# A change to a kernel

A Trainium2 kernel in raw Bass. Each change is traced through the code before it is run; then its result is given, and at the end why.

## The inputs

The reference program's inputs, by name, type and shape:

~~~text
x: float32 [16, 128, 256]
ctx_2048: float32 [16, 128, 256]
_lenS2: int32 [16]
mask_BxS2_bk0: bool [16, 128]
g_xattn: float32 [4]
g_ffn: float32 [4]
L0_ffn_w_gate_up: float32 [1408, 256]
L0_ffn_w_down: float32 [256, 704]
L1_xattn_decay: float32 []
L1_xattn_W_in: float32 [256, 256]
L1_xattn_b_in: float32 [256]
L1_xattn_W_out: float32 [256, 256]
L1_xattn_b_out: float32 [256]
L1_xattn_gamma: float32 [256]
L1_xattn_beta: float32 [256]
L1_ffn_factors: float32 [8, 256, 256]
L1_ffn_bias: float32 [256]
L2_ffn_gate_w: float32 [8, 256]
L2_ffn_w1: float32 [8, 128, 256]
L2_ffn_w2: float32 [8, 256, 128]
L2_ffn_w3: float32 [8, 128, 256]
L2_ffn_sw1: float32 [128, 256]
L2_ffn_sw2: float32 [256, 128]
L2_ffn_sw3: float32 [128, 256]
L3_xattn_w_q: float32 [256, 256]
L3_xattn_b_q: float32 [256]
L3_xattn_w_k: float32 [256, 256]
L3_xattn_b_k: float32 [256]
L3_xattn_w_v: float32 [256, 256]
L3_xattn_b_v: float32 [256]
L3_xattn_w_k_img: float32 [256, 256]
L3_xattn_b_k_img: float32 [256]
L3_xattn_w_v_img: float32 [256, 256]
L3_xattn_b_v_img: float32 [256]
L3_xattn_w_o: float32 [256, 256]
L3_xattn_b_o: float32 [256]
L3_xattn_g_q: float32 [256]
L3_xattn_g_k: float32 [256]
L3_xattn_g_k_img: float32 [256]
L3_ffn_Wr: float32 [256, 7]
L3_ffn_br: float32 [7]
L3_ffn_gate_bias: float32 [7]
L3_ffn_Wup: float32 [7, 256, 256]
L3_ffn_bup: float32 [7, 256]
L3_ffn_Wgate: float32 [7, 256, 256]
L3_ffn_bgate: float32 [7, 256]
L3_ffn_Wdown: float32 [7, 256, 256]
L3_ffn_bdown: float32 [7, 256]
L3_ffn_Wsu: float32 [256, 256]
L3_ffn_bsu: float32 [256]
L3_ffn_Wsg: float32 [256, 256]
L3_ffn_bsg: float32 [256]
L3_ffn_Wsd: float32 [256, 256]
L3_ffn_bsd: float32 [256]
~~~

## The kernel

This version passes the check below. Parts that the changes do not touch are left out, as marked.

~~~python
from contextlib import ExitStack
import numpy as np
import concourse.bass as bass
# ... lines 4 to 9 stand in the diff
AX = mybir.AxisListType
P = 128
NT = 16
D = 256
H = 16
HD = D // H
HV = 32
# ... lines 17 to 19 left out
E2 = 8
HID = 128
E3 = 7
GT = 4
NG = NT // GT
GN = GT * P
# ... lines 26 to 30 left out
N_BIAS = 5 * D + (E3 + 1) * D
def wait(eng, sem, value):
    if isinstance(value, int) and value <= 0:
        return
    eng.wait_ge(sem, value)
def carry(eng, count):
    eng.sem_inc(count, 1)
def tile_pairs(eng, body, peel=1):
    for i in range(peel):
        body(2 * i, i == 0, False)
# ... lines 41 to 46 stand in the diff
            return ctx.enter_context(nc.sbuf_tensor(name, shape, dt))
        made = {}
        def sem(name):
# ... lines 50 to 59 stand in the diff
        mv2 = sb("mv2", [P, 2, 2])
        mv = sb("mv", [P, NT, 2])
        var_eps = sb("var_eps", [P, 2])
        rstd = sb("rstd", [P, NT])
        ident = sb("ident", [P, P])
        ident_bf = sb("ident_bf", [P, P], BF16)
        causal_bf = sb("causal_bf", [P, P], BF16)
        anti = sb("anti", [P, P])
        lower = sb("lower", [P, 8, 8])
        exp_sel = sb("exp_sel", [3 * E2, E2, P], BF16)
        ones3 = sb("ones3", [35, P], BF16)
# ... lines 71 to 77 stand in the diff
        probs_t = sb("probs_t", [P, 2, 512])
        row_max = sb("row_max", [P, 2, H])
        rsum = sb("rsum", [P, H])
        o_n = sb("o_n", [P, 2, D])
        o_t = sb("o_t", [P, 2, P])
        o_cols = xt[:, :, :, :].rearrange("p s j n -> p (s j n)")
        early = sb("early", [P, 12 * 1024])
        wgu_raw = early[:, 0:11 * D].rearrange("p (o d) -> p o d", o=11)
        wdn_raw = early[:, 11 * D:11 * D + 2 * I0].rearrange("p (o d) -> p o d", o=2)
# ... lines 87 to 93 stand in the diff
        s_dn = mid[:, 2176 + 2 * I0:2176 + 2 * I0 + D]
        w3q = mid[:, 0:2 * D].rearrange("p (j n) -> p j n", j=2)
        w3kv = mid[:, 2 * D:6 * D].rearrange("p (j n) -> p j n", j=2)
        w3o = mid[:, 6 * D:8 * D].rearrange("p (j n) -> p j n", j=2)
        g3q = mid[:, 8 * D:9 * D]
        g3k = mid[:, 9 * D:10 * D]
# ... lines 100 to 106 stand in the diff
        w_out = late[:, 2 * D:4 * D].rearrange("p (j n) -> p j n", j=2)
        b_in = late[0:NT, 4 * D:5 * D]
# ... lines 109 to 115 stand in the diff
        bup3 = sb("bup3", [P, E3 + 1, 2])
        bga3 = sb("bga3", [P, E3 + 1, 2])
        bias_src = sb("bias_src", [P, N_BIAS // P])
        bias_res = sb("bias_res", [P, 2, N_BIAS // P])
        bias_hml = sb("bias_hml", [P, 3, N_BIAS // P], BF16)
        rows_bf = sb("rows_bf", [35, N_BIAS], BF16)
        bias3 = rows_bf[32:35, :]
# ... lines 123 to 128 stand in the diff
        hsc = sb("hsc", [P, 2, 4])
        xq_r = work[:, 0:512].rearrange("p (s d) -> p s d", s=2)
        xq = work[:, 512:768].bitcast(BF16).rearrange("p (s d) -> p s d", s=2)
        xqt = work[:, 768:1024].bitcast(BF16).rearrange("p (s j n) -> p s j n", s=2, j=2)
        gact = work[:, 1024:1024 + 2 * I0].rearrange("p (s n) -> p s n", s=2)
        uact = work[:, 2432:2432 + 2 * I0].rearrange("p (s n) -> p s n", s=2)
        hq = work[:, 3840:3840 + I0].bitcast(BF16).rearrange("p (s n) -> p s n", s=2)
        hqt = work[:, 4544:4544 + 384].bitcast(BF16).rearrange("p (j n) -> p j n", j=6)
        s_bc = work[:, 0:1024].rearrange("p (s n) -> p s n", s=2)
        a_s = work[:, 1024:2048].rearrange("p (s n) -> p s n", s=2)
        b_s = work[:, 2048:3072].rearrange("p (s n) -> p s n", s=2)
# ... lines 140 to 154 stand in the diff
        rdec = w2d[:, 0, P:2 * P]
        wcol = sb("wcol", [P, 2])
        wsel = w2d[:, 1, :].rearrange("p (t n) -> p t n", t=NT)
        summ_t = sb("summ_t", [P, 2, 2, NT])
        summ3 = sb("summ3", [P, 3, D], BF16)
        tmp = work[:, 0:1024].rearrange("p (a s d) -> p a s d", a=2, s=2)
        yb = tmp[:, 0]
        yst = sb("yst", [P, 2, 8])
        p_l2 = probs_t[:, 0, 0:2 * P].rearrange("p (s n) -> p s n", s=2)
        pt_l2 = probs_t[:, 1, 0:2 * P].rearrange("p (s n) -> p s n", s=2)
        sc_l2 = sb("sc_l2", [P, 2, 4])
        rc_l2 = sb("rc_l2", [P, 2])
        sq = work[:, 1024:1024 + 4 * D].rearrange("p (u k d) -> p u k d", u=2, k=2)
# ... lines 168 to 171 left out
        ps = ctx.enter_context(nc.psum_tensor("ps", [P, 8, 512], F32))
        TP = 6
# ... lines 174 to 177 left out
        def bank(k, n=512, n0=0):
            return ps[:, k, n0:n]
        def bank_bf(k):
            return ps[:, k, :].bitcast(BF16)
        def cols(buf, t):
            return buf[:, :, bass.ds(t * P, P)]
        FRONT = {0: 0, 3: NT, 4: 2 * NT, 5: 3 * NT, 6: 4 * NT, 7: 5 * NT}
        USED = {L: ("front.tr", n) for L, n in FRONT.items()} | {1: ("qf.xround", 0), 2: ("mem.y", 0)}
        block = ctx.enter_context(nc.Block())
        def stage_attention(sp, A):
            t0n = 0 if A == 0 else NT
            kz = kz0 if A == 0 else kz3
            if A == 0:
                sp.wait_ge(sem("load.ctx"), 32)
                sp.wait_ge(sem("wt.tr"), 1)
            else:
                sp.wait_ge(sem("qkv.mm"), NT)
            sp.wait_ge(sem("stage.zero"), 1 if A == 0 else 2)
            def body(t0, first, last):
                for u in range(2):
                    t = t0 + u
                    if not first:
                        sp.wait_ge(sem("att.scored"), NC * (t0n + t - 1))
                        carry(sp, sem("carried.sp"))
                    sp.wait_ge(sem("front.out") if A == 0 else sem("qkv.out"), t + 1)
                    carry(sp, sem("carried.sp"))
                    sp.dma_start(qt[:, u], cols(xt_all, t)).then_inc(sem(f"att.q{u}"), 16)
# ... lines 205 to 209 left out
        def _(sp):
            xr = a["x"].rearrange("b s d -> s b d")
            for i in range(4):
                sp.dma_start(x[:, 4 * i:4 * i + 4, :], xr[:, 4 * i:4 * i + 4, :]).then_inc(sem(f"load.x{i}"), 16)
            for dst, name in ((ident, "ident"), (ident_bf, "ident_bf"), (causal_bf, "causal_bf"), (anti, "anti"),
                              (consts, "consts"), (gates, "gates"), (ones3, "ones3")):
                sp.dma_start(dst[:, :], a[name]).then_inc(sem("load.const"), 16)
            for dst, name in ((lower, "lower"), (exp_sel, "exp_sel")):
                sp.dma_start(dst[:, :, :], a[name]).then_inc(sem("load.const"), 16)
            sp.dma_start(wgu_raw, a["w_gu"].rearrange("(o p) d -> p o d", p=P)).then_inc(sem("load.ffn0"), 16)
            sp.dma_start(wdn_raw, a["w_dn"].rearrange("(o p) d -> p o d", p=P)).then_inc(sem("load.ffn0"), 16)
            sp.dma_start(ctx_cols[:, :, :, :], a["ctx_cols"]).then_inc(sem("load.ctx"), 16)
            sp.dma_start(ctx_rows[:, :, :], a["ctx_rows"].rearrange("b s d -> s b d")).then_inc(sem("load.ctx"), 16)
            sp.dma_start(bias_src[:, :], a["bias"]).then_inc(sem("load.bias"), 16)
            for dst, name in ((w_in, "w_in"), (w_out, "w_out"), (wsel, "wsel_c"), (b_in, "b_in"),
                              (b_out, "b_out"), (gam[:, :], "gam"), (bet[:, :], "bet")):
                sp.dma_start(dst, a[name]).then_inc(sem("load.mem"), 16)
            sp.dma_start(kdec[:, 0:1], a["decay"]).then_inc(sem("load.mem"), 16)
            sp.dma_start(mask_u8, a["mask"]).then_inc(sem("load.mask"), 16)
            sp.wait_ge(sem("bias.part"), 5)
            for k in range(3):
                sp.dma_start(rows_bf[32 + k:33 + k, :].rearrange("o (p n) -> o p n", p=P),
                             bias_hml[:, k, :]).then_inc(sem("bias.rows"), 16)
            stage_attention(sp, 0)
            sp.wait_ge(sem("att.scored"), NC * NT)
            sp.dma_start(fac, a["fac"]).then_inc(sem("load.fac"), 16)
            sp.wait_ge(sem("mem.s3"), 1)
            sp.wait_ge(sem("mask.valid"), 1)
            sp.wait_ge(sem("mask.add"), 1)
            sp.dma_start(w2u, a["w2u"]).then_inc(sem("load.w2"), 16)
            for dst, name in ((w2d, "w2d"), (wr2, "wr2"), (wr3, "wr3"), (br3, "br3"), (bup3, "bup3"), (bga3, "bga3")):
                sp.dma_start(dst[:, :, :], a[name]).then_inc(sem("load.w2"), 16)
            sp.wait_ge(sem("resid1"), NT)
            for dst, name in ((w3q, "w3q"), (w3kv, "w3kv"), (w3o, "w3o")):
                sp.dma_start(dst, a[name]).then_inc(sem("load.w3x"), 16)
            for dst, name in ((g3q, "g3q"), (g3k, "g3k")):
                sp.dma_start(dst, a[name]).then_inc(sem("load.w3x"), 16)
# ... lines 247 to 256 stand in the diff
        def _(pool):
            TT = pool.tensor_tensor
            def deviations(L):
                def body(t, first, last):
                    pool.wait_ge(sem("stats"), NT * L + t + 2)
                    if not (first and L == 0):
                        pool.wait_ge(sem("ln.rstd"), NT * L + t)
                    if first and L:
                        pool.wait_ge(sem("xn"), NT * L)
                    TT(var_eps[:, :], mv[:, bass.ds(t, 2), 1], consts[:, 1:2].to_broadcast([P, 2]), ALU.add
                       ).then_inc(sem("ln.var"), 2)
                    pool.wait_ge(sem("ln.var"), NT * L + t + 2)
                    TT(rstd[:, bass.ds(t, 2)], var_eps[:, :], consts[:, 0:1].to_broadcast([P, 2]), ALU.pow
                       ).then_inc(sem("ln.rstd"), 2)
                tile_pairs(pool, body)
            def layernorm1(t):
                for u in range(2):
                    pool.wait_ge(sem("ln.rstd"), NT + t + 2)
                    if isinstance(t, int) and t == 0:
                        pool.wait_ge(sem("front.tr"), NT - 1 + u)
                    else:
                        pool.wait_ge(sem("qf.xround"), t + u - 1)
                    TT(xn[:, u], x[:, t + u, :], mv[:, t + u, 0:1].to_broadcast([P, D]),
                       ALU.subtract).then_inc(sem("ln.sub"), 1)
# ... lines 281 to 284 left out
            def stage_values(A, t):
                n0 = 0 if A == 0 else NC * NT
                for u in range(2):
# ... lines 288 to 293 left out
                    pool.tensor_copy(vaug[:, u, :, 0:HD], ctx_rows[:, t + u, :].rearrange("p (h d) -> p h d", h=H)
                                     ).then_inc(sem("att.staged"), 1)
            pool.wait_ge(sem("load.const"), 16 * 9)
            pool.wait_ge(sem("load.bias"), 16)
            pool.tensor_copy(bias_hml[:, 0], bias_src[:, :]).then_inc(sem("bias.part"), 1)
            pool.wait_ge(sem("bias.part"), 1)
            TT(bias_res[:, 0], bias_src[:, :], bias_hml[:, 0], ALU.subtract).then_inc(sem("bias.part"), 1)
            pool.wait_ge(sem("bias.part"), 2)
            pool.tensor_copy(bias_hml[:, 1], bias_res[:, 0]).then_inc(sem("bias.part"), 1)
            pool.wait_ge(sem("bias.part"), 3)
            TT(bias_res[:, 1], bias_res[:, 0], bias_hml[:, 1], ALU.subtract).then_inc(sem("bias.part"), 1)
            pool.wait_ge(sem("bias.part"), 4)
            pool.tensor_copy(bias_hml[:, 2], bias_res[:, 1]).then_inc(sem("bias.part"), 1)
            deviations(0)
            pool.wait_ge(sem("load.ctx"), 32)
            pool.wait_ge(sem("stage.zero"), 1)
            tile_pairs(pool, lambda t, first, last: stage_values(0, t))
            pool.wait_ge(sem("load.fac"), 16)
            for r in range(1, 8):
                if r > 1:
                    pool.wait_ge(sem("mix.sum"), r - 1)
                TT(w_mix[:, :, :], fac[:, 0] if r == 1 else w_mix[:, :, :], fac[:, r], ALU.add).then_inc(sem("mix.sum"), 1)
# ... lines 316 to 320 left out
            def beta(t, first, last):
                for u in range(2):
                    pool.wait_ge(sem("xn"), 2 * NT + t + u + 1)
                    TT(x[:, t + u, :], x[:, t + u, :], bet[:, :], ALU.add).then_inc(sem("mem.bet"), 1)
                pool.wait_ge(sem("mem.aggr"), t + 2)
                wait(pool, sem("resid2"), t)
                TT(yst[:, :, 3], yst[:, :, 1], consts[:, 1:2].to_broadcast([P, 2]), ALU.add).then_inc(sem("mem.var"), 2)
                pool.wait_ge(sem("mem.var"), t + 2)
                TT(yst[:, :, 2], yst[:, :, 3], consts[:, 0:1].to_broadcast([P, 2]), ALU.pow).then_inc(sem("mem.rstd"), 2)
# ... lines 330 to 334 left out
            def stage_k(t, first, last):
                for u in range(2):
                    wait(pool, sem("qkv.mm"), t + u - 1)
                    pool.tensor_copy(kst[:, u], ctx_cols[:, t + u, :, :]).then_inc(sem("qkv.k_in"), 1)
            def project_tiles(t, first, last):
                if not last:
                    stage_k(t + 2, False, last)
                pool.wait_ge(sem("qkv.mean"), t + 2)
                wait(pool, sem("qkv.normed"), t)
                TT(rms[:, :, :], rms_e[:, :, :], consts[:, 0:1].unsqueeze(2).to_broadcast([P, 2, 2]), ALU.pow
                   ).then_inc(sem("qkv.rms"), 2)
            pool.wait_ge(sem("att.tr"), NC * NT)
            stage_k(0, True, False)
            tile_pairs(pool, project_tiles)
# ... lines 349 to 354 stand in the diff
                for u in range(2):
                    act.wait_ge(sem("front.tr"), FRONT[L] + t + u + 1)
                    dst(t + u, u)
                    act.activation(dst(t + u, u), bank(TP + u, D).rearrange("p (j n) -> p j n", j=2),
                                   ACT.Copy).then_inc(sem("front.out"), 1)
            act.wait_ge(sem("load.const"), 16 * 9)
            act.activation(tg[:, :], gates[:, :], ACT.Tanh).then_inc(sem("tg"), 1)
            tile_pairs(act, lambda t, first, last: front(0, t, lambda tt, u: cols(xt_all, tt)))
            act.wait_ge(sem("wt.tr"), 1)
            for j in range(2):
                act.activation(w_gu[:, j, 0:1024], bank_bf(2 * j)[:, 0:1024], ACT.Copy)
                act.activation(w_gu[:, j, 1024:2 * I0], bank_bf(2 * j + 1)[:, 0:2 * I0 - 1024], ACT.Copy)
            act.activation(w_dn[:, 0:4], bank_bf(4)[:, :].rearrange("p (k n) -> p k n", k=4), ACT.Copy)
            act.activation(w_dn[:, 4], bank_bf(5)[:, 0:D], ACT.Copy)
            act.activation(w_dn[0:64, 5], bank_bf(5)[0:64, D:2 * D], ACT.Copy).then_inc(sem("wt.out"), 1)
# ... lines 370 to 374 left out
            act.activation(s_dn, bank(3, D), ACT.Copy).then_inc(sem("ws.out"), 1)
            def attention(A):
# ... lines 377 to 382 left out
                def evac(t, c):
                    act.wait_ge(sem("att.tr"), n0 + NC * t + c + 1)
                    wait(act, sem("att.pv"), n0 + NC * t + c - 1)
                    act.activation(probs_t[:, c % 2], bank(4 + c % 2), ACT.Copy).then_inc(sem("att.evac"), 1)
                def o_evac(t):
                    act.wait_ge(sem("out3.tr"), t + 1)
                    wait(act, sem("out3.proj"), t)
                    act.activation(o_t[:, :, :], bank(7, D).rearrange("p (j n) -> p j n", j=2), ACT.Copy
                                   ).then_inc(sem("out3.out"), 1)
                def cols_evac(t):
                    act.wait_ge(sem("att.pv"), n0 + NC * (t + 1))
                    wait(act, sem("att.rows"), t0n + t)
                    act.activation(o_cols[:, :], bank(6), ACT.Copy).then_inc(sem("att.cols"), 1)
                exp(0, 0, 0)
                exp(0, 1, 0)
                def body(t0, first, last):
                    for u in range(2):
                        t = t0 + u
                        before = not (first and u == 0)
# ... lines 402 to 416 left out
            act.wait_ge(sem("load.mem"), 16 * 8)
            act.activation(kdec[:, 1:2], kdec[:, 0:1], ACT.Exp, scale=-1.0).then_inc(sem("dec.exp"), 1)
            act.wait_ge(sem("mem.c"), 1)
            act.activation(summ[:, 0], ps[0:NT, 0, 0:D], ACT.Copy).then_inc(sem("mem.c_out"), 1)
# ... lines 421 to 424 left out
            def x_evac(t, u):
                act.wait_ge(sem("qf.xtr"), t + 1)
                wait(act, sem("qf.gu"), t - 1)
# ... lines 428 to 430 left out
            def ffn0(t0, first, last):
                for u in range(2):
                    t = t0 + u
                    act.wait_ge(sem("qf.g"), t + 1)
                    act.activation(gact[:, u], gact[:, u], ACT.Silu).then_inc(sem("qf.silu"), 1)
# ... lines 436 to 438 left out
                    act.activation(gact[:, u], gact[:, u], ACT.Identity, scale=hsc[:, u, 2:3],
                                   bias=consts[:, 3:4]).then_inc(sem("qf.hround"), 1)
                    act.wait_ge(sem("qf.htr"), t + 1)
                    wait(act, sem("qf.down"), t)
                    act.activation(hqt[:, 0:5], bank_bf(4)[:, 0:640].rearrange("p (k n) -> p k n", k=5), ACT.Copy)
                    act.activation(hqt[0:64, 5], bank_bf(4)[0:64, 640:768], ACT.Copy).then_inc(sem("qf.hout"), 1)
            tile_pairs(act, ffn0)
            def front_ring(L):
                def body(t, first, last):
# ... lines 448 to 454 stand in the diff
                return body
            tile_pairs(act, front_ring(3))
            def evac_l2(t):
                for u in range(2):
                    act.wait_ge(sem("l2.tr"), t + u + 1)
                    wait(act, sem("l2.pv"), t + u - 1)
                    act.activation(pt_l2[:, u], bank(2 + u, P), ACT.Copy).then_inc(sem("l2.evac"), 1)
            def attention2(t, first, last):
# ... lines 463 to 465 left out
                for u in range(2):
                    act.wait_ge(sem("l2.bias"), t + u + 1)
# ... lines 468 to 479 left out
            with act.Fori(0, NG) as g:
                for e in range(E2 + 1):
                    n = (E2 + 1) * g + e
                    if e < E2:
                        act.wait_ge(sem("m2.share"), E2 * g + e + 1)
                        if e >= 2:
                            act.wait_ge(sem("m2.bs"), E2 * g + e - 1)
                        act.activation(s_bc[:, e % 2], bank(6), ACT.Copy).then_inc(sem("m2.share_out"), 1)
                        act.wait_ge(sem("m2.as"), E2 * g + e + 1)
                        act.activation(a_s[:, e % 2], a_s[:, e % 2], ACT.Silu).then_inc(sem("m2.silu"), 1)
                    else:
                        act.wait_ge(sem("m2.up"), n + 1)
                        act.activation(a_s[:, e % 2], bank(e % 2), ACT.Silu).then_inc(sem("m2.silu"), 1)
            def project(t, first, last):
                for u in range(2):
                    act.wait_ge(sem("front.tr"), FRONT[6] + t + u + 1)
                    wait(act, sem("qkv.mm"), t + u - 1)
                    act.activation(xt[:, u], bank(TP + u, D).rearrange("p (j n) -> p j n", j=2),
                                   ACT.Copy).then_inc(sem("front.out"), 1)
                if not first:
                    qk_evac(t - 2)
                for u in range(2):
                    act.wait_ge(sem("qkv.mm"), t + u + 1)
                    wait(act, sem("qkv.rms"), t + u - 1)
                    act.activation(sq[:, u, 0], bank(2 * u, D), ACT.Square, accum_out=ss[:, u, 0:1])
                    act.activation(sq[:, u, 1], bank(2 * u + 1, D), ACT.Square, accum_out=ss[:, u, 1:2])
                    act.activation(ctx_rows[:, t + u, :], bank(2 * u + 1, 2 * D, D), ACT.Copy).then_inc(sem("qkv.sq"), 1)
            def qk_evac(t):
                for u in range(2):
                    act.wait_ge(sem("qkv.tr"), t + u + 1)
                    act.activation(cols(xt_all, t + u), bank(4 + u, D).rearrange("p (j n) -> p j n", j=2), ACT.Copy)
                    act.activation(ctx_cols[:, t + u, :, :], bank(4 + u, 2 * D, D).rearrange("p (j n) -> p j n", j=2),
                                   ACT.Copy).then_inc(sem("qkv.out"), 1)
# ... lines 513 to 540 stand in the diff
                dve.wait_ge(sem("bn.aggr"), NT * L + t + 2)
                dve.tensor_copy(mv[:, bass.ds(t, 2), :], mv2[:, :, :]).then_inc(sem("stats"), 2)
            def norm_x(L, t):
                for u in range(2):
                    dve.wait_ge(sem("ln.rstd"), NT * L + t + 2)
                    if isinstance(t, int) and t == 0:
                        if L:
                            dve.wait_ge(sem(USED[L - 1][0]), USED[L - 1][1] + NT - 1 + u)
                    else:
                        dve.wait_ge(sem(USED[L][0]), USED[L][1] + t + u - 1)
                    dve.tensor_scalar(xn[:, u], x[:, t + u, :], mv[:, t + u, 0:1], rstd[:, bass.ds(t + u, 1)],
                                      ALU.subtract, ALU.mult).then_inc(sem("xn"), 1)
            def tile_stats(L, t, ready):
                dve.wait_ge(ready, t + 2)
                carry(dve, sem("carried.dve"))
                for u in range(2):
                    dve.bn_stats(st6[:, u], x[:, t + u, :]).then_inc(sem("bn"), 1)
                dve.wait_ge(sem("bn"), NT * L + t + 2)
                carry(dve, sem("carried.dve"))
# ... lines 560 to 562 left out
            def add_gated(L, t, in0, gate):
                dve.scalar_tensor_tensor(x[:, t, :], in0, gate, x[:, t, :], ALU.mult, ALU.add
                                         ).then_inc(sem(f"resid{L}"), 1)
# ... lines 566 to 573 left out
            for q in range(4):
                dve.wait_ge(sem(f"load.x{q}"), 16)
# ... lines 576 to 583 left out
            dve.wait_ge(sem("load.ffn0"), 32)
# ... lines 585 to 599 left out
            def attention(A):
                t0n = 0 if A == 0 else NT
                n0 = NC * t0n
                L = 0 if A == 0 else 6
# ... lines 604 to 637 left out
                dve.wait_ge(sem("tg"), 1)
# ... lines 639 to 826 left out
            def route(n, E, s):
# ... lines 828 to 841 left out
                dve.tensor_reduce(cnt[:, :, 0:E], ra, AX.X, ALU.add).then_inc(sem("dve.step"), 1)
# ... lines 843 to 851 left out
            dve.tensor_tensor(pe2[:, :, :], pe2[:, :, :], pe2_hml[:, :, 0], ALU.subtract).then_inc(sem("dve.step"), 1)
# ... lines 853 to 855 left out
            dve.tensor_tensor(pe2[:, :, :], pe2[:, :, :], pe2_hml[:, :, 1], ALU.subtract).then_inc(sem("dve.step"), 1)
            dve.wait_ge(sem("dve.step"), 22)
            dve.tensor_copy(pe2_hml[:, :, 2], pe2[:, :, :]).then_inc(sem("rt2.parts"), 1)
            with dve.Fori(0, NG) as g:
                for e in range(E2 + 1):
                    n = (E2 + 1) * g + e
                    u = e % 2
                    dve.wait_ge(sem("m2.up"), n + 1)
# ... lines 864 to 871 left out
                    dve.wait_ge(sem("m2.silu"), n + 1)
                    if e >= 2:
                        dve.wait_ge(sem("m2.down"), n - 1)
                    dve.tensor_tensor(h2[:, u], a_s[:, u], b_s[:, u] if e < E2 else bank(2 + u), ALU.mult
                                      ).then_inc(sem("m2.h"), 1)
                dve.wait_ge(sem("m2.down"), (E2 + 1) * (g + 1))
                for v in range(2):
                    xv = x[:, bass.ds(4 * g + 2 * v, 2), :].rearrange("p t d -> p (t d)")
                    dve.scalar_tensor_tensor(xv, bank(4 + v), tg[:, 6:7], xv, ALU.mult, ALU.add
                                             ).then_inc(sem("resid5"), 2)
                    tile_stats(6, 4 * g + 2 * v, sem("resid5"))
            def qk_norm(t, first, last):
# ... lines 884 to 886 left out
                wait(dve, sem("qkv.rms"), t)
                dve.tensor_scalar(rms_e[:, :, :], ss[:, :, :], 1.0 / D, RMS_EPS, ALU.mult, ALU.add).then_inc(sem("qkv.mean"), 2)
                for u in range(2):
                    dve.wait_ge(sem("qkv.rms"), t + u + 1)
                    wait(dve, sem("qkv.tr"), t + u - 1)
                    dve.scalar_tensor_tensor(qk_n[:, u, 0], bank(2 * u, D), rms[:, u, 0:1], g3q, ALU.mult, ALU.mult)
                    dve.scalar_tensor_tensor(qk_n[:, u, 1], bank(2 * u + 1, D), rms[:, u, 1:2], g3k, ALU.mult,
                                             ALU.mult).then_inc(sem("qkv.normed"), 1)
            dve.wait_ge(sem("load.w3x"), 16 * 5)
            dve.wait_ge(sem("m2.down"), (E2 + 1) * NG)
            zero_stage(kz3, 2)
            norm_x(6, 0)
# ... lines 899 to 908 stand in the diff
            dve.tensor_tensor(p3[:, :, :], lg3[:, :, :], gbb, ALU.add).then_inc(sem("rt3.gate"), 1)
            dve.wait_ge(sem("rt3.gate"), 2)
            route(22, E3, p3[:, :, :])
            dve.tensor_scalar(p3[:, :, :], cnt[:, :, 0:E3], 2.0, None, ALU.is_lt).then_inc(sem("dve.step"), 1)
            dve.wait_ge(sem("dve.step"), 28)
            dve.tensor_tensor(z3[:, :, :], lg3[:, :, :], p3[:, :, :], ALU.mult).then_inc(sem("dve.step"), 1)
            dve.tensor_scalar(p3[:, :, :], p3[:, :, :], -1.0, -NEG, ALU.add, ALU.mult).then_inc(sem("dve.step"), 1)
            dve.wait_ge(sem("dve.step"), 30)
            dve.tensor_tensor(z3[:, :, :], z3[:, :, :], p3[:, :, :], ALU.add).then_inc(sem("dve.step"), 1)
# ... lines 918 to 920 left out
            dve.tensor_tensor(z3[:, :, :], z3[:, :, :], mx3[:, 0].unsqueeze(2).to_broadcast([P, NT, E3]), ALU.subtract
                              ).then_inc(sem("rt3.sub"), 1)
            dve.wait_ge(sem("rt3.exp"), 1)
            dve.tensor_reduce(mx3[:, 1], z3[:, :, :], AX.X, ALU.add).then_inc(sem("dve.step"), 1)
            dve.wait_ge(sem("dve.step"), 33)
            dve.reciprocal(mx3[:, 0], mx3[:, 1]).then_inc(sem("dve.step"), 1)
            dve.wait_ge(sem("dve.step"), 34)
            dve.tensor_scalar(mx3[:, 1], mx3[:, 0], tg[:, 7:8], None, ALU.mult).then_inc(sem("dve.step"), 1)
            dve.wait_ge(sem("dve.step"), 35)
# ... lines 930 to 954 stand in the diff
            def front(L, t, u, guard):
                pe.wait_ge(sem("xn"), NT * L + t + 1)
                if isinstance(t, int) and t < 2:
                    guard(u)
                else:
                    pe.wait_ge(sem("front.out"), FRONT[L] + t - 1)
                for j in range(2):
                    op = pe.transpose(ps[:, TP + u, j * P:(j + 1) * P], xn[:, u, j * P:(j + 1) * P], ident[:, :])
                op.then_inc(sem("front.tr"), 1)
            pe.wait_ge(sem("load.const"), 16 * 9)
            def front0(t, first, last):
                for u in range(2):
                    front(0, t + u, u, lambda u: None)
# ... lines 968 to 984 left out
            def attention(A):
# ... lines 986 to 988 left out
                def scores(t, c, u):
# ... lines 990 to 992 left out
                    wait(pe, sem("att.subbed"), n0 + NC * t + c - 3)
# ... lines 994 to 998 left out
                def turn(t, c, u):
                    pe.wait_ge(sem("att.exped"), n0 + NC * t + c + 1)
                    wait(pe, sem("att.evac"), n0 + NC * t + c - 1)
# ... lines 1002 to 1005 left out
                def values(t, c, u):
                    pe.wait_ge(sem("att.evac"), n0 + NC * t + c + 1)
                    if c == 0:
                        pe.wait_ge(sem("att.staged"), t0n + t + 1)
                        wait(pe, sem("att.cols"), t0n + t)
# ... lines 1011 to 1036 left out
                def body(t0, first, last):
                    for u in range(2):
                        t = t0 + u
                        before = not (first and u == 0)
# ... lines 1041 to 1184 left out
            def up2(g, e):
                u = e % 2
                if e == 0:
                    pe.wait_ge(sem("resid5"), NT // NG * g)
                if e >= 2:
                    pe.wait_ge(sem("m2.h"), (E2 + 1) * g + e - 1)
                if 0 < e < E2:
                    pe.wait_ge(sem("m2.share_out"), E2 * g + e)
# ... lines 1193 to 1199 left out
                op.then_inc(sem("m2.up"), 1)
            def down2(g, e):
                pe.wait_ge(sem("m2.h"), (E2 + 1) * g + e + 1)
# ... lines 1203 to 1205 left out
                op.then_inc(sem("m2.down"), 1)
# ... lines 1207 to 1212 left out
            pe.wait_ge(sem("load.w3x"), 16 * 5)
            pe.wait_ge(sem("resid5"), NT)
            def turn_qk(t):
                for u in range(2):
                    pe.wait_ge(sem("qkv.normed"), t + u + 1)
                    wait(pe, sem("qkv.out"), t + u - 1)
# ... lines 1219 to 1223 left out
            def project(t, first, last):
                for u in range(2):
                    front(6, t + u, u, lambda u: pe.wait_ge(sem("front.out"), FRONT[5] + NT))
                if not first:
                    turn_qk(t - 2)
                for u in range(2):
                    pe.wait_ge(sem("front.out"), FRONT[6] + t + u + 1)
                    pe.wait_ge(sem("qkv.k_in"), t + u + 1)
                    wait(pe, sem("qkv.normed"), t + u - 1)
                    wait(pe, sem("qkv.sq"), t + u - 1)
                    mm(bank(2 * u, D), ones3[32:35, :], b_q, start=True, stop=False)
                    for j in range(2):
                        mm(bank(2 * u, D), xt[:, u, j, :], w3q[:, j, :], start=False, stop=(j == 1))
                    mm(bank(2 * u + 1), ones3[32:35, :], b_kv, start=True, stop=False)
                    for j in range(2):
                        op = mm(bank(2 * u + 1), kst[:, u, j, :], w3kv[:, j, :], start=False, stop=(j == 1))
                    op.then_inc(sem("qkv.mm"), 1)
            tile_pairs(pe, project, peel=2)
            turn_qk(NT - 2)
            pe.wait_ge(sem("qkv.out"), NT)
            pe.wait_ge(sem("qkv.sq"), NT)
            pe.wait_ge(sem("front.out"), FRONT[6] + NT)
            attention(3)
            pe.wait_ge(sem("resid6"), NT)
            tile_pairs(pe, router(7, E3, wr3))
# ... lines 1249 to 1290 stand in the diff
    def rows2(w):
        return np.ascontiguousarray(w.reshape(2, P, -1).transpose(1, 0, 2))
    def all_rows(v, n=P):
        return np.ascontiguousarray(np.broadcast_to(v.reshape(1, -1), (n, v.size)))
    def experts(w):
        return w.reshape(w.shape[0], 2, P, w.shape[2]).transpose(2, 0, 1, 3)
    ctx_x = g["ctx_2048"]
# ... lines 1298 to 1314 left out
    bias = np.concatenate([g["L1_ffn_bias"], g["L3_xattn_b_q"], g["L3_xattn_b_k_img"], g["L3_xattn_b_v_img"],
# ... lines 1316 to 1359 left out
~~~

## The check

Each version is built for the chip and then run in the instruction-level simulator with its race detector on. The run must end, and the outputs must be finite and agree with the reference within bounds. A version can fail by a data race, a semaphore race, a deadlock, NaN or inf, wrong values, a read of memory that it has not written, or a refusal by the build. The simulator fills memory that was never written with NaN and refuses most reads of bytes that still belong to an earlier tile. The race detector takes semaphore waits and drains, with what follows from them, as order. Queue order serves between TensorE's matmuls and transposes, except in the row-tile case below; on another engine it does not order a compute instruction's write after an earlier compute instruction's read, whatever the distance. It also counts as data races, when nothing orders them, two engines on one PSUM bank and 32-partition quadrant, reads included; two matmuls from different row tiles of one tiling mode into one bank and quadrant; and two Pool instructions in which different Q7 cores both read or both write the same 16 partitions, the cores being counted from each operand's start partition. A wait on an engine's compute instruction covers its earlier compute instructions. Most reads of SBUF or PSUM bytes last written under another tensor's name are refused, padding included.

## Change 1, to the kernel above

~~~diff
--- before.py
+++ after.py
@@ -4,6 +4,7 @@
 from concourse import mybir
 F32 = mybir.dt.float32
 BF16 = mybir.dt.bfloat16
+F32R = mybir.dt.float32r
 U8 = mybir.dt.uint8
 ALU = mybir.AluOpType
 ACT = mybir.ActivationFunctionType
@@ -41,6 +42,22 @@
     with eng.Fori(peel, NT // 2 - 1) as i:
         body(2 * i, False, False)
     body(NT - 2, False, True)
+def unit_steps(eng, step):
+    n = (E3 + 1) * NG // 8
+    for k in range(8):
+        step(0, k)
+    with eng.Fori(1, n - 1) as i:
+        for k in range(8):
+            step(i, k)
+    for k in range(8):
+        step(n - 1, k)
+    for k in range(3):
+        step(n, k)
+def unit(i, k, behind):
+    k -= behind
+    if isinstance(i, int) and not 0 <= 8 * i + k < (E3 + 1) * NG:
+        return None
+    return 8 * i + k, 2 * i + k // 4, k % 4, (k // 4) % 2, k % 2
 def build(nc, a, out):
     with ExitStack() as ctx:
         def sb(name, shape, dt=F32):
@@ -50,10 +67,29 @@
             if name not in made:
                 made[name] = ctx.enter_context(nc.semaphore(name))
             return made[name]
+        with ExitStack() as before:
+            def sb1(name, shape):
+                return before.enter_context(nc.sbuf_tensor(name, shape, F32))
+            ctx_rows = sb1("ctx_rows", [P, NT, D])
+            mid = sb1("mid", [P, 3840])
+            ctx_cols = sb1("ctx_cols", [P, NT, 2, P])
+            xt_all = sb1("xt_all", [P, 2, NT * P])
+            w2d = sb1("w2d", [P, E2 + 1, D])
+            late = sb1("late", [P, 4 * (E2 + 1) * HID])
+            work = sb1("work", [P, 6176])
+        w3_hi = sb("w3_hi", [P, 2, 3, 2, D], F32R)
+        g3_hi = sb("g3_hi", [P, 2, 2, GN], F32R)
+        g3_lo = sb("g3_lo", [P, 2, 2, GN], F32R)
+        sb("gap0", [P, 4096 + 3840 - 3072 - 4096])
+        xt_lo = sb("xt_lo", [P, 2, NT * P], F32R)
+        xt_hi = sb("xt_hi", [P, 2, NT * P], F32R)
+        w3_lo = sb("w3_lo", [P, 2, 3, 2, D], F32R)
+        u3_lo = sb("u3_lo", [P, 2, 2, GN], F32R)
+        g3_0 = sb("g3_0", [P, 2, GN])
+        sb("gap1", [P, 2304 + 4608 - 3072 - 2048 - 1024 + 2048])
+        u3_hi = sb("u3_hi", [P, 2, 2, GN], F32R)
+        sb("gap2", [P, 6176 - 4096])
         x = sb("x", [P, NT, D])
-        ctx_rows = sb("ctx_rows", [P, NT, D])
-        ctx_cols = sb("ctx_cols", [P, NT, 2, P])
-        xt_all = sb("xt_all", [P, 2, NT * P])
         xn = sb("xn", [P, 2, D])
         xt = sb("xt", [P, 2, 2, P])
         st6 = sb("st6", [P, 2, 6])
@@ -71,7 +107,6 @@
         consts = sb("consts", [P, 5])
         gates = sb("gates", [P, 8])
         tg = sb("tg", [P, 8])
-        work = sb("work", [P, 6176])
         probs = work[:, 0:4096].rearrange("p (s c n) -> p s c n", s=2, c=NC)
         vaug = work[:, 4096:5120].rearrange("p (s h v) -> p s h v", s=2, h=H)
         qt = work[:, 5664:6176].rearrange("p (s j n) -> p s j n", s=2, j=2)
@@ -87,7 +122,6 @@
         fac = early[:, 11 * D + 2 * I0:11 * D + 2 * I0 + 4096].rearrange("p (r j e) -> p r j e", r=8, j=2)
         kz0 = early[:, 8192:12288].rearrange("p (s j h n) -> p s j h n", s=2, j=2, h=8)
         w3f = early[:, :].rearrange("p (m e j n) -> p m e j n", m=3, e=E3 + 1, j=2)
-        mid = sb("mid", [P, 3840])
         w_gu = mid[:, 0:2 * I0].bitcast(BF16).rearrange("p (j n) -> p j n", j=2)
         w_dn = mid[:, 2 * I0:2 * I0 + 768].bitcast(BF16).rearrange("p (j n) -> p j n", j=6)
         s_gu = mid[:, 2176:2176 + 2 * I0].rearrange("p (c n) -> p c n", c=4)
@@ -100,7 +134,6 @@
         w_mix = sb("w_mix", [P, 2, D])
         gam = sb("gam", [P, D])
         bet = sb("bet", [P, D])
-        late = sb("late", [P, 4 * (E2 + 1) * HID])
         w2u = late[:, :].rearrange("p (j e w n) -> p j e w n", j=2, e=E2 + 1, w=2)
         kz3 = late[:, 0:4096].rearrange("p (s j h n) -> p s j h n", s=2, j=2, h=8)
         w_in = late[:, 0:2 * D].rearrange("p (j n) -> p j n", j=2)
@@ -109,7 +142,6 @@
         b_out = late[0:NT, 5 * D:6 * D]
         summ = late[0:NT, 6 * D:9 * D].rearrange("p (k n) -> p k n", k=3)
         mask_u8 = late[:, 9 * D:9 * D + 512].bitcast(U8).rearrange("p (t n) -> p t n", t=NT)
-        w2d = sb("w2d", [P, E2 + 1, D])
         wr2 = sb("wr2", [P, 2, E2])
         wr3 = sb("wr3", [P, 2, E3])
         br3 = sb("br3", [P, 2, E3])
@@ -123,6 +155,7 @@
         mask_bf = rows_bf[0:1, 0:NT * P].rearrange("p (t n) -> p t n", t=NT)
         pe2_t = rows_bf[0:3 * E2, 0:NT * P]
         b_mix, b_q, b_kv, b_o, b_dn = (bias3[:, i * D:j * D] for i, j in ((0, 1), (1, 2), (2, 4), (4, 5), (5, 13)))
+        b_dn3 = rows_bf[0:3, 0:(E3 + 1) * D]
         valid = sb("valid", [P, NT])
         amax = sb("amax", [P, 2, 4])
         wsc = sb("wsc", [P, 3, 13])
@@ -140,15 +173,18 @@
         h2 = work[:, 3072:4096].rearrange("p (s n) -> p s n", s=2)
         rt_a = work[:, 0:1024]
         rt_b = work[:, 1024:2048]
-        u3 = work[:, 0:2048].rearrange("p (s j n) -> p s j n", s=2, j=2)
-        g3 = work[:, 2048:4096].rearrange("p (s j n) -> p s j n", s=2, j=2)
+        def halves(buf, s=1):
+            return buf.rearrange("p (s j n) -> p s j n", s=s, j=2)
+        u3 = halves(work[:, 0:2048], 2)
+        g3 = (g3_0, halves(probs_t[:, :, :].rearrange("p s n -> p (s n)"))[:, 0])
         sig = work[:, 4096:4224].rearrange("p (t e) -> p t e", t=NT)
         cnt = work[:, 4224:4352].rearrange("p (t e) -> p t e", t=NT)
         pe2 = work[:, 4352:4480].rearrange("p (t e) -> p t e", t=NT)
         pe2_hml = work[:, 4480:4672].bitcast(BF16).rearrange("p (t k e) -> p t k e", t=NT, k=3)
         lg3 = work[:, 4672:4784].rearrange("p (t e) -> p t e", t=NT)
         z3 = work[:, 4784:4896].rearrange("p (t e) -> p t e", t=NT)
-        p3 = work[:, 4896:5008].rearrange("p (t e) -> p t e", t=NT)
+        p3_all = work[:, 4896:5024].rearrange("p (t e) -> p t e", t=NT)
+        p3 = p3_all[:, :, 0:E3]
         mx3 = sb("mx3", [P, 2, NT])
         kdec = sb("kdec", [P, 4])
         ones_row = w2d[:, 0, 0:P]
@@ -247,10 +283,12 @@
             sp.wait_ge(sem("mix.sum"), 8)
             for m, name in enumerate(("w3up", "w3ga", "w3dn")):
                 sp.dma_start(w3f[:, m], a[name]).then_inc(sem("load.w3f"), 16)
+            sp.wait_ge(sem("resid5"), NT)
+            sp.dma_start(b_dn3, b_dn).then_inc(sem("load.bdn"), 16)
             stage_attention(sp, 3)
             outr = out.rearrange("b s d -> s b d")
             for g in range(NG):
-                sp.wait_ge(sem("m3.added"), (E3 + 1) * (g + 1))
+                sp.wait_ge(sem("m3.added"), NG * E3 + g + 1)
                 sp.dma_start(outr[:, 4 * g:4 * g + 4, :], x[:, 4 * g:4 * g + 4, :]).then_inc(sem("stored"), 16)
             sp.wait_ge(sem("stored"), 16 * NG)
         @block.gpsimd
@@ -349,6 +387,11 @@
             pool.wait_ge(sem("stage.zero"), 2)
             tile_pairs(pool, lambda t, first, last: stage_values(3, t))
             deviations(7)
+            def low_x(t, first, last):
+                for u in range(2):
+                    pool.wait_ge(sem("front.out"), FRONT[7] + t + u + 1)
+                    TT(cols(xt_lo, t + u), xt[:, u], cols(xt_hi, t + u).bitcast(F32), ALU.subtract).then_inc(sem("front7.low"), 1)
+            tile_pairs(pool, low_x)
         @block.scalar
         def _(act):
             def front(L, t, dst, bf=False):
@@ -448,7 +491,10 @@
                     for u in range(2):
                         act.wait_ge(sem("front.tr"), FRONT[L] + t + u + 1)
                         if L in (5, 7):
-                            act.activation(cols(xt_all, t + u), bank(TP + u, D).rearrange("p (j n) -> p j n", j=2), ACT.Copy)
+                            act.activation(cols(xt_all if L == 5 else xt_hi, t + u),
+                                           bank(TP + u, D).rearrange("p (j n) -> p j n", j=2), ACT.Copy)
+                        if L == 7:
+                            wait(act, sem("front7.low"), t + u - 1)
                         wait(act, sem(f"main{L}"), t + u - 1)
                         act.activation(xt[:, u], bank(TP + u, D).rearrange("p (j n) -> p j n", j=2),
                                        ACT.Copy).then_inc(sem("front.out"), 1)
@@ -513,28 +559,44 @@
             tile_pairs(act, project, peel=2)
             qk_evac(NT - 2)
             attention(3)
+            def high(e, slot):
+                act.activation(w3_hi[:, slot].rearrange("p m j n -> p m (j n)"),
+                               w3f[:, :, e].rearrange("p m j n -> p m (j n)"), ACT.Copy).then_inc(sem("m3.whi"), 1)
+            act.wait_ge(sem("load.w3f"), 48)
+            act.wait_ge(sem("att.staged"), 2 * NT)
+            high(0, 0)
             tile_pairs(act, front_ring(7))
             act.wait_ge(sem("rt3.sub"), 1)
             act.activation(z3[:, :, :], z3[:, :, :], ACT.Exp).then_inc(sem("rt3.exp"), 1)
-            with act.Fori(0, NG) as g:
-                for s in range(E3 + 3):
-                    if s < E3 + 1:
-                        n = (E3 + 1) * g + s
-                        act.wait_ge(sem("m3.up"), n + 1)
-                        if s >= 2:
-                            act.wait_ge(sem("m3.h"), n - 1)
-                        for j in range(2):
-                            op = act.activation(u3[:, s % 2, j], bank(j), ACT.Identity, bias=bup3[:, s, j:j + 1])
-                        op.then_inc(sem("m3.u"), 1)
-                    if 1 <= s < E3 + 2:
-                        e = s - 1
-                        n = (E3 + 1) * g + e
-                        act.wait_ge(sem("m3.gate"), n + 1)
-                        if e >= 2:
-                            act.wait_ge(sem("m3.down"), n - 1)
-                        for j in range(2):
-                            op = act.activation(g3[:, e % 2, j], bank(2 + j), ACT.Silu, bias=bga3[:, e, j:j + 1])
-                        op.then_inc(sem("m3.silu"), 1)
+            def experts3(i, k):
+                if v := unit(i, k, 2):
+                    n, e, g, we, u = v
+                    act.wait_ge(sem("m3.h"), n + 1)
+                    wait(act, sem("m3.down"), n - 1)
+                    act.activation(g3_hi[:, u], g3[u][:, :, :], ACT.Copy).then_inc(sem("m3.ghi"), 1)
+                if v := unit(i, k, 0):
+                    n, e, g, we, u = v
+                    act.wait_ge(sem("m3.up"), n + 1)
+                    wait(act, sem("m3.gate"), n - 1)
+                    wait(act, sem("m3.h"), n - 1)
+                    carry(act, sem("carried.act"))
+                    for j in range(2):
+                        act.activation(u3[:, u, j], bank(j), ACT.Identity, bias=bup3[:, e, j:j + 1])
+                    for j in range(2):
+                        op = act.activation(u3_hi[:, u, j], bank(j), ACT.Identity, bias=bup3[:, e, j:j + 1])
+                    op.then_inc(sem("m3.u"), 1)
+                if v := unit(i, k, 1):
+                    n, e, g, we, u = v
+                    act.wait_ge(sem("m3.gate"), n + 1)
+                    wait(act, sem("m3.glo"), n - 1)
+                    carry(act, sem("carried.act"))
+                    for j in range(2):
+                        op = act.activation(g3[u][:, j], bank(2 + j), ACT.Silu, bias=bga3[:, e, j:j + 1])
+                    op.then_inc(sem("m3.silu"), 1)
+                if k % 4 == 2 and (v := unit(i, k, -4)):
+                    wait(act, sem("m3.down"), v[0] - 6)
+                    high(v[1], v[3])
+            unit_steps(act, experts3)
         @block.vector
         def _(dve):
             def keep_stats(L, t):
@@ -899,10 +961,19 @@
             tile_pairs(dve, qk_norm)
             attention(3)
             tile_pairs(dve, lambda t, first, last: norm_x(7, t))
+            def low(e, slot):
+                dve.wait_ge(sem("m3.whi"), e + 1)
+                dve.tensor_tensor(w3_lo[:, slot].rearrange("p m j n -> p m (j n)"),
+                                  w3f[:, :, e].rearrange("p m j n -> p m (j n)"),
+                                  w3_hi[:, slot].rearrange("p m j n -> p m (j n)").bitcast(F32), ALU.subtract
+                                  ).then_inc(sem("m3.wlo"), 1)
+            dve.wait_ge(sem("resid5"), NT)
+            low(0, 0)
             dve.wait_ge(sem("load.w2"), 16 * 7)
             dve.wait_ge(sem("main7"), NT)
             brb = br3[:, 0:1, :].to_broadcast([P, NT, E3])
             gbb = br3[:, 1:2, :].to_broadcast([P, NT, E3])
+            dve.tensor_copy(p3_all[:, :, E3:E3 + 1], tg[:, 7:8].unsqueeze(1).to_broadcast([P, NT, 1]))
             dve.tensor_tensor(lg3[:, :, :], bank(0, NT * E3).rearrange("p (t e) -> p t e", t=NT), brb, ALU.add
                               ).then_inc(sem("rt3.gate"), 1)
             dve.wait_ge(sem("rt3.gate"), 1)
@@ -930,25 +1001,32 @@
             dve.tensor_tensor(p3[:, :, :], z3[:, :, :], mx3[:, 1].unsqueeze(2).to_broadcast([P, NT, E3]), ALU.mult
                               ).then_inc(sem("dve.step"), 1)
             dve.wait_ge(sem("dve.step"), 36)
-            with dve.Fori(0, NG) as g:
-                for s in range(1, E3 + 3):
-                    if s < E3 + 2:
-                        e = s - 1
-                        n = (E3 + 1) * g + e
-                        dve.wait_ge(sem("m3.silu"), n + 1)
-                        dve.tensor_tensor(g3[:, e % 2], g3[:, e % 2], u3[:, e % 2], ALU.mult).then_inc(sem("m3.h"), 1)
-                    if s >= 2:
-                        e = s - 2
-                        n = (E3 + 1) * g + e
-                        dve.wait_ge(sem("m3.down"), n + 1)
-                        if e:
-                            dve.wait_ge(sem("m3.added"), n)
-                        for v in range(4):
-                            gate = p3[:, 4 * g + v, e:e + 1] if e < E3 else tg[:, 7:8]
-                            xv = x[:, 4 * g + v, :]
-                            op = dve.scalar_tensor_tensor(xv, ps[:, 4 + v // 2, (v % 2) * D:(v % 2 + 1) * D], gate, xv,
-                                                          ALU.mult, ALU.add)
-                        op.then_inc(sem("m3.added"), 1)
+            def experts3(i, k):
+                if v := unit(i, k, 2):
+                    n, e, g, we, u = v
+                    dve.wait_ge(sem("m3.ghi"), n + 1)
+                    dve.tensor_tensor(g3_lo[:, u], g3[u][:, :, :], g3_hi[:, u].bitcast(F32), ALU.subtract).then_inc(sem("m3.glo"), 1)
+                if v := unit(i, k, 3):
+                    n, e, g, we, u = v
+                    dve.wait_ge(sem("m3.down"), n + 1)
+                    wait(dve, sem("m3.added"), n - 3)
+                    for t in range(4):
+                        xr = x[:, 4 * g + t, :]
+                        op = dve.scalar_tensor_tensor(xr, ps[:, 4 + t // 2, (t % 2) * D:(t % 2 + 1) * D],
+                                                      p3_all[:, 4 * g + t, bass.ds(e, 1)], xr, ALU.mult, ALU.add)
+                    op.then_inc(sem("m3.added"), 1)
+                if v := unit(i, k, 0):
+                    n, e, g, we, u = v
+                    dve.wait_ge(sem("m3.u"), n + 1)
+                    wait(dve, sem("m3.gate"), n - 1)
+                    dve.tensor_tensor(u3_lo[:, u], u3[:, u], u3_hi[:, u].bitcast(F32), ALU.subtract).then_inc(sem("m3.ulo"), 1)
+                if v := unit(i, k, 1):
+                    n, e, g, we, u = v
+                    dve.wait_ge(sem("m3.silu"), n + 1)
+                    dve.tensor_tensor(g3[u][:, :, :], g3[u][:, :, :], u3[:, u], ALU.mult).then_inc(sem("m3.h"), 1)
+                if k % 4 == 2 and (v := unit(i, k, -4)):
+                    low(v[1], v[3])
+            unit_steps(dve, experts3)
         @block.tensor
         def _(pe):
             mm = pe.matmul
@@ -1249,42 +1327,47 @@
             pe.wait_ge(sem("load.w3f"), 48)
             pe.wait_ge(sem("rt3.gate"), 1)
             pe.wait_ge(sem("front.out"), FRONT[7] + NT)
-            def up3(g, e):
-                if e:
-                    pe.wait_ge(sem("m3.u"), (E3 + 1) * g + e)
-                for i in range(2):
-                    for j in range(2):
-                        op = mm(bank(i), w3f[:, 0, e, j, i * P:(i + 1) * P], xt_all[:, j, bass.ds(g * GN, GN)],
-                                start=(j == 0), stop=(j == 1))
-                op.then_inc(sem("m3.up"), 1)
-            def gate3(g, e):
-                pe.wait_ge(sem("m3.u"), (E3 + 1) * g + e + 1)
-                if e:
-                    pe.wait_ge(sem("m3.silu"), (E3 + 1) * g + e)
-                for i in range(2):
-                    for j in range(2):
-                        op = mm(bank(2 + i), w3f[:, 1, e, j, i * P:(i + 1) * P], u3[:, e % 2, j, :],
-                                start=(j == 0), stop=(j == 1))
-                op.then_inc(sem("m3.gate"), 1)
-            def down3(g, e):
-                pe.wait_ge(sem("m3.h"), (E3 + 1) * g + e + 1)
-                if e:
-                    pe.wait_ge(sem("m3.added"), (E3 + 1) * g + e)
-                for v in range(4):
-                    o = ps[:, 4 + v // 2, (v % 2) * D:(v % 2 + 1) * D]
-                    mm(o, ones3[32:35, :], b_dn[:, e * D:(e + 1) * D], start=True, stop=False)
-                    for j in range(2):
-                        op = mm(o, g3[:, e % 2, j, v * P:(v + 1) * P], w3f[:, 2, e, j, :], start=False, stop=(j == 1))
-                op.then_inc(sem("m3.down"), 1)
-            with pe.Fori(0, NG) as g:
-                pe.wait_ge(sem("m3.added"), (E3 + 1) * g)
-                for s in range(E3 + 3):
-                    if s < E3 + 1:
-                        up3(g, s)
-                    if 1 <= s < E3 + 2:
-                        gate3(g, s - 1)
-                    if s >= 2:
-                        down3(g, s - 2)
+            pe.wait_ge(sem("front7.low"), NT)
+            pe.wait_ge(sem("load.bdn"), 16)
+            def experts3(i, k):
+                if v := unit(i, k, 0):
+                    n, e, g, we, u = v
+                    if g == 0:
+                        pe.wait_ge(sem("m3.wlo"), e + 1)
+                    wait(pe, sem("m3.u"), n)
+                    tok = slice(g * GN, (g + 1) * GN)
+                    for c in range(2):
+                        for j in range(2):
+                            w = slice(c * P, (c + 1) * P)
+                            mm(bank(c), w3_hi[:, we, 0, j, w], xt_hi[:, j, tok], start=(j == 0), stop=False)
+                            mm(bank(c), w3_hi[:, we, 0, j, w], xt_lo[:, j, tok], start=False, stop=False)
+                            op = mm(bank(c), w3_lo[:, we, 0, j, w], xt_hi[:, j, tok], start=False, stop=(j == 1))
+                    op.then_inc(sem("m3.up"), 1)
+                if v := unit(i, k, 1):
+                    n, e, g, we, u = v
+                    pe.wait_ge(sem("m3.ulo"), n + 1)
+                    wait(pe, sem("m3.silu"), n)
+                    for c in range(2):
+                        for j in range(2):
+                            w = slice(c * P, (c + 1) * P)
+                            mm(bank(2 + c), w3_hi[:, we, 1, j, w], u3_hi[:, u, j, :], start=(j == 0), stop=False)
+                            mm(bank(2 + c), w3_hi[:, we, 1, j, w], u3_lo[:, u, j, :], start=False, stop=False)
+                            op = mm(bank(2 + c), w3_lo[:, we, 1, j, w], u3_hi[:, u, j, :], start=False, stop=(j == 1))
+                    op.then_inc(sem("m3.gate"), 1)
+                if v := unit(i, k, 2):
+                    n, e, g, we, u = v
+                    pe.wait_ge(sem("m3.glo"), n + 1)
+                    wait(pe, sem("m3.added"), n)
+                    for t in range(4):
+                        o = ps[:, 4 + t // 2, (t % 2) * D:(t % 2 + 1) * D]
+                        tok = slice(t * P, (t + 1) * P)
+                        for j in range(2):
+                            mm(o, g3_hi[:, u, j, tok], w3_hi[:, we, 2, j, :], start=(j == 0), stop=False)
+                            mm(o, g3_hi[:, u, j, tok], w3_lo[:, we, 2, j, :], start=False, stop=False)
+                            mm(o, g3_lo[:, u, j, tok], w3_hi[:, we, 2, j, :], start=False, stop=False)
+                        op = mm(o, ones3[0:3, :], b_dn3[:, bass.ds(e * D, D)], start=False, stop=True)
+                    op.then_inc(sem("m3.down"), 1)
+            unit_steps(pe, experts3)
 def layouts(inputs):
     bf = mybir.dt.np(BF16)
     g = {k: np.asarray(v) for k, v in inputs.items()}
~~~

### Trace

1. The hunks, in order.
- Adds `F32R`.
- Adds `unit_steps` (n = 4: steps s = 8i+k, 0 to 34) and `unit`, giving n, expert e, group g, weight slot `we`, slot u.
- Moves `ctx_rows`, `mid`, `ctx_cols`, `xt_all`, `w2d`, `late`, `work` into a stack `before` that closes at once, then allocates new float32r tensors, `g3_0` and gaps.
- Four hunks remove the old allocations of those seven tensors.
- Adds `b_dn3 = rows_bf[0:3, 0:2048]`.
- `u3` stays on `work[:, 0:2048]`; `g3` becomes `g3_0` and a view of `probs_t`; `p3_all` gains a column.
- SP: DMA `b_dn` to `b_dn3` (`load.bdn`); the store waits `m3.added` ≥ 29+g.
- Pool: `low_x` writes `xt_lo` (`front7.low`).
- ACT: `front_ring(7)` writes `xt_hi`; `high`; new `experts3`.
- DVE: `low`; column 7 of `p3_all`; new `experts3`.
- PE: new `experts3`, banks 0 to 5.

2. Overlay, in fp32 elements, if freed space is reused from the same base (the gap arithmetic implies it). Old: `ctx_rows` 0–4096, `mid` –7936, `ctx_cols` –12032, `xt_all` –16128, `w2d` –18432, `late` –23040, `work` –29216. New: `w3_hi` 0–3072, `g3_hi` –5120, `g3_lo` –7168, `gap0` (768) –7936, `xt_lo` –12032, `xt_hi` –16128, `w3_lo` –19200, `u3_lo` –21248, `g3_0` –22272, `gap1` (2816) –25088, `u3_hi` –27136, `gap2` (2080) –29216. Both end at 29216, so `x` starts clear and space does not grow. `u3` (23040–25088) lies in `gap1`. `u3_hi` covers `work[2048:4096]`. `lg3`, `z3`, `p3_all` (`work[4672:5024]`) lie in `gap2` and keep the name `work`.

3. `w3_hi` over `ctx_rows`. `high(0, 0)` follows `act.wait_ge(sem("att.staged"), 2 * NT)`, the increment of Pool's last `tensor_copy` from `ctx_rows`. That wait closes it; `load.w3f` ≥ 48 covers the source.

4. `w3_lo` over `w2d` and `late[0:768]`. Slot 0 is 16128–17664, inside `w2d` alone. Does `low(0, 0)` follow PE's layer-2 reads? `dve.wait_ge(sem("m2.down"), (E2 + 1) * NG)` precedes it. Slot 1 reaches `kz3`; its first write is `low(1, 1)` at s = 2, behind the `main7` ≥ 16 wait, a PE increment after `attention(3)`. The SP writes into `kz3` are left out (lines 205 to 209).

5. `xt_hi` over `xt_all`, `xt_lo` over `ctx_cols`. ACT writes after `front.tr` ≥ 80+t+u+1, which PE raises after `pe.wait_ge(sem("resid6"), NT)`. SP's `qt` loads from `xt_all` feed the PE scores that precede `resid6`. `low_x` follows `front.out` and thus the same chain. The router body is left out; the ring slot `xt[:, u]` is still written for it. ACT's rewrite of `xt[:, u]` waits `front7.low` ≥ t+u-1: for tile 2 that is 1, Pool's read of tile 0. Pool's wait on `front.out` covers the earlier `xt_hi` copy.

6. `b_dn3` shares bytes with `pe2_t` and `mask_bf` under the one name `rows_bf`. The DMA waits `resid5` ≥ 16, which follows `m2.down` ≥ 36, hence all of PE's layer 2. Its source came under SP's `bias.rows` DMAs, whose wait is in lines left out; the projections that use `bias3` are far earlier in the chain. `ones3[0:3]` was loaded whole, and PE waits `load.bdn` ≥ 16.

7. `unit` by hand. i = 0, k = 0, behind 1 gives −1, None. i = 1, k = 0, behind 2: k = −2, n = 6, e = 2+(−1) = 1, g = 2, `we` = 1, u = 0; correct, as n = 4e+g. i = 4, k = 2, behind 3: n = 31, e = 7, g = 3. Each stage runs 32 units. Inside `Fori` (i = 1, 2) the smallest wait value is `m3.added` ≥ n−3 with n = 5, positive.

8. Deadlock? At step s PE does up(s), gate(s−1), down(s−2).
- up(s) needs `m3.u` ≥ s, from ACT step s−1.
- gate(s−1) needs `m3.ulo` ≥ s, from DVE step s−1.
- down(s−2) needs `m3.glo` ≥ s−1, first in DVE step s, behind ACT's `m3.ghi` (first in ACT step s), which needs `m3.h` ≥ s−1 and `m3.down` ≥ s−3, both from earlier steps.
- `m3.added` ≥ s−2 is unit s−3, second in DVE step s, needing down(s−3).
- ACT's u(s) needs `m3.up` ≥ s+1, and silu(s−1) needs `m3.gate` ≥ s and `m3.glo` ≥ s−2, all available.
No cycle forms.

9. Weight ring. At s = 2, 6, …, 26 `unit(i, k, -4)` gives n' = s+4, experts 1 to 7; s = 30 gives None. At s = 6, `high(2, 0)` overwrites expert 0's slot, last read by down(3); it waits `m3.down` ≥ 10−6 = 4, exactly that. down(3) is PE step 5. `low(2, 0)` waits `m3.whi` ≥ 3, which inherits that order. Did `low(0, 0)` finish reading `w3_hi` slot 0? PE's up(0) waited `m3.wlo` ≥ 1 before down(3). PE's up(4) waits `m3.wlo` ≥ 2, raised at DVE step 2.

10. Slot rings.
- `u3[u]` write at n: readers are ulo(n−2) and h(n−2); `m3.h` ≥ n−1 covers both.
- `u3_hi[u]`, `u3_lo[u]`: `m3.gate` ≥ n−1.
- `g3[u]` Silu write: `m3.glo` ≥ n−1, which followed ghi(n−2).
- h(n) reads `u3`: `m3.silu` ≥ n+1 covers ACT's earlier u(n).
- `g3_hi[u]` write: `m3.down` ≥ n−1, which followed glo(n−2).
- `g3_lo[u]`: `m3.ghi` ≥ n+1 inherits it.
First writes follow `m3.up` ≥ 1, after all PE work on `mid`, `late`, `probs` and `probs_t`. Each new name is written whole before it is read.

11. PSUM. Banks 0, 1: up(n) waits `m3.u` ≥ n, and up(0) follows `rt3.gate` ≥ 1, DVE's read of bank 0. Banks 2, 3: `m3.silu` ≥ n. Banks 4, 5: `m3.added` ≥ n. Two groups share a bank in sequence, each closed before the next `start=True`. The bias matmul starts at partition 0, like its K = 128 neighbours, so no second row tile writes the bank.

12. `x` and the gates. added(n) waits `m3.added` ≥ n−3, unit n−4, the same g. Expert 7 of group g is unit 28+g, so the store's 29+g is exact. The copy into column 7 has no increment, but `dve.step` ≥ 36 waits on a later DVE instruction. Old tenants of `work[4896:5024]` are `vaug`, read by PE before `main7`.

13. Operands. Register-indexed `e` appears on `bup3`, `bga3`, `w3f`, `p3_all` and the moving operand `b_dn3`; stationary operands use `we` and `u`, which are plain integers. Pool touches SBUF only, all operands from partition 0. Outputs are 512 and 256 columns. Whether ACT, DVE and Pool may write float32r outputs, and how they round, the Trainium skill does not say. In value, hi·hi + hi·lo + lo·hi drops only lo·lo.

14. Weighing. No race, cycle or unwritten read was found in the printed lines. The remaining doubt is a build refusal over float32r operands or registers in the long `Fori` bodies, which nothing printed decides. The riskiest new access is `high` rewriting `w3_hi[:, slot]`, closed by `wait(act, sem("m3.down"), v[0] - 6)`. The forecast is a pass.

Verdict before the run: it passes the check (chance of passing: 66 in 100).

### Result

The version passed the check.

## Why change 1 passed

A near version read memory that it had not written, or went out of bounds:

~~~text
RuntimeError: Attempt to read data for sbuf tensor xt_all (id: 9) accessed memory that's potentially conflicting with
  - xt_hi (line 64, 
~~~

From that version to this one:

~~~diff
--- before.py
+++ after.py
@@ -391,5 +391,5 @@
                 for u in range(2):
                     pool.wait_ge(sem("front.out"), FRONT[7] + t + u + 1)
-                    TT(cols(xt_lo, t + u), xt[:, u], cols(xt_all, t + u), ALU.subtract).then_inc(sem("front7.low"), 1)
+                    TT(cols(xt_lo, t + u), xt[:, u], cols(xt_hi, t + u).bitcast(F32), ALU.subtract).then_inc(sem("front7.low"), 1)
             tile_pairs(pool, low_x)
         @block.scalar
~~~

The most fragile place is the overlay. `before` closes at once, so the new tensors reuse the old bytes: `xt_hi` spans elements 12032 to 16128, exactly where `xt_all` lay.

The deciding rule comes from the check: most reads of SBUF or PSUM bytes last written under another tensor's name are refused. In `front_ring(7)` ACT writes `cols(xt_all if L == 5 else xt_hi, t + u)`, so from layer 7 on those bytes carry the name `xt_hi`.

The line that keeps this right is Pool's read in `low_x`, `cols(xt_hi, t + u).bitcast(F32)`. It uses the writer's name. `pool.wait_ge(sem("front.out"), FRONT[7] + t + u + 1)` orders it, because that increment sits on the ACT copy that follows the `xt_hi` write.

The near version read `cols(xt_all, t + u)` there: the same addresses under the old name. The message names that pair, a read of `xt_all` conflicting with `xt_hi`, and so confirms the overlap. Other printed reads of `xt_all`, such as SP's `qt` loads, also stand in the passing kernel. They come while the bytes were last written as `xt_all`.

On a chip both names address the same bytes, so the near fault is likely checker only (not run). The simulator pass settles nothing about float32r rounding on the chip.

The trace in hindsight. Step 2 found the overlay and step 5 the order, but no step checked the name under which `low_x` reads; the overlay offsets recount correctly.

- Step 1, "Four hunks remove the old allocations of those seven tensors": they remove four; `ctx_rows`, `ctx_cols` and `xt_all` go in the hunk that adds `before`.
- Step 6, "the projections that use `bias3` are far earlier": the printed ones, on `b_q` and `b_kv`, follow `resid5` ≥ 16, as the DMA does.
- Step 10, "written whole before it is read": `xt_hi` is read tile by tile in `low_x`, after each tile's write.
- Step 12, "Old tenants of `work[4896:5024]` are `vaug`": `hqt`, on `work[4544:4928]`, is another, from an earlier layer.

Steps 4, 5 and 6 rested on left-out lines, step 2 on an assumed base that the message supports. The result settles the build doubts over float32r and registers.

To carry over. When a change overlays new tensors on freed ones, add up the offsets, then check for each new read that it uses the name under which those bytes were last written, with a `bitcast` where only the dtype differs.
